# A change to a kernel

A Trainium2 kernel in raw Bass. Each change is traced through the code before it is run; then its result is given, and at the end why.

## The inputs

From the reference program:

~~~python
kernel_name = 'mk_decoder_postln_d1_seqx_r4_2f5ab5'
~~~

The reference program's inputs, by name, type and shape:

~~~text
x: float32 [8, 256, 256]
ctx_1024: float32 [8, 256, 256]
L0_attn_Wq: float32 [256, 256]
L0_attn_Wk: float32 [256, 256]
L0_attn_Wv: float32 [256, 256]
L0_attn_Wf: float32 [256, 256]
L0_attn_g_norm_w: float32 [64]
L0_attn_Wo: float32 [256, 256]
L0_xattn_W_Q: float32 [16, 256, 16]
L0_xattn_W_K: float32 [16, 256, 16]
L0_xattn_W_V: float32 [16, 256, 16]
L0_xattn_g_w: float32 [256, 256]
L0_xattn_g_b: float32 [256]
L0_xattn_out_w: float32 [256, 256]
L0_xattn_out_b: float32 [256]
L0_ffn_w1: float32 [256, 1024]
L0_ffn_b1: float32 [1024]
L0_ffn_w2: float32 [1024, 256]
L0_ffn_b2: float32 [256]
~~~

## The kernel

This version passes the check below. Parts that the changes do not touch are left out, as marked.

~~~python
import numpy as np
import concourse.bass as bass
from concourse import mybir
from concourse.alu_op_type import AluOpType as ALU
F32, F32R = mybir.dt.float32, mybir.dt.float32r
ACT = mybir.ActivationFunctionType
AX = mybir.AxisListType
B, T, D = 8, 256, 256
P = 128
NC = T // P
KK = D // P
HA, MA = 4, 64
HB, EB = 16, 16
F = 1024
NF = F // P
TT = 512
NT = B * T // TT
EPS = 1e-5
BIG = 1e30
PACK = T * KK
def decoder_kernel(nc, x_tok, x_feat, c_feat, wq, wk, wv, wf, gcol, wo, rq, rk, rv, gw, gb, ow, ob,
                   w1, b1, w2, b2, ident, mask, decay_w, rope, parity, state_mask, out):
    place = {}
    def sb(name, shape):
        place[name] = (nc.sbuf_base + 31) // 32 * 32
        return nc.alloc_sbuf_tensor(name, shape, F32)
    def over(name, shape, dtype, at, start=0):
        return nc.alloc_sbuf_tensor_at(name, shape, dtype, offset=place[at] + 4 * start)
    def sem(name):
        return nc.alloc_semaphore(name)
    def halves(ap):
        return ap.rearrange("p (c d) -> p c d", c=NC)
    W2 = sb("W2", [P, NF, D])
    Wq, Wk, Wv, Wf = (W2[:, 2 * n:2 * n + 2, :] for n in range(4))
    def split_weight(name, at, start=0):
        return (nc.alloc_sbuf_tensor(name + "h", [P, KK, D], F32R), over(name + "l", [P, KK, D], F32R, at, start))
    Wo, Gcol = sb("Wo", [P, KK, D]), sb("Gcol", [P, 1])
    RQ, RK, RV, GW, OW = (sb(n, [P, KK, D]) for n in ("RQ", "RK", "RV", "GW", "OW"))
    Wq2, Wk2, Wv2 = (split_weight(w, "W2", n * PACK) for n, w in enumerate(("Wq", "Wk", "Wv")))
    Wo2, RQ2, RK2, RV2, GW2, OW2 = (split_weight(w, w) for w in ("Wo", "RQ", "RK", "RV", "GW", "OW"))
    GB, OB, B2 = sb("GB", [P, D]), sb("OB", [P, D]), sb("B2", [P, D])
# ... lines 42 to 54 left out
    def split_tile(name, at=None):
        lower = over(name + "l", [P, KK, T], F32R, at) if at else nc.alloc_sbuf_tensor(name + "l", [P, KK, T], F32R)
        return nc.alloc_sbuf_tensor(name + "h", [P, KK, T], F32R), lower
    xTp, thq, thk = sb("xTp", [P, KK, T]), sb("thq", [P, PACK]), sb("thk", [P, PACK])
    xTp2 = split_tile("xTp", "xTp")
    kTs, qTs, vs = sb("kTs", [P, PACK]), sb("qTs", [P, PACK]), sb("vs", [P, PACK])
    work_a = sb("work_a", [P, 12 * PACK])
# ... lines 62 to 67 left out
    PT = Sm
    Hv = sb("Hv", [P, D])
    osq = lg
    on, onT = pa, split_tile("onT")
# ... lines 72 to 74 left out
    cT2 = split_tile("cT", "cT")
    x1b, x1T = sb("x1b", [P, NC, D]), split_tile("x1T")
    work_c = sb("work_c", [P, 10 * PACK])
    qc, qs, kc, ks = (work_c[:, n * PACK:(n + 1) * PACK] for n in range(4))
    qx, kx, vb = qc, kc, sb("vb", [P, D])
    Vp = work_b[:, 4 * PACK:].rearrange("p (a w) -> p a w", a=NC * KK)
    gz, gt = sb("gz", [P, PACK]), sb("gt", [P, PACK])
    gate = gt
    qxT = sb("qxT", [P, KK, P])
    qxP = work_c[:, 4 * PACK:6 * PACK].rearrange("p (g c a t) -> p g c a t", g=KK, c=NC, a=2)
    kxT = work_c[:, 6 * PACK:7 * PACK].rearrange("p (g c t) -> p g c t", g=KK, c=NC)
    St = sb("St", [P, KK, P])
    NR = 8
    RS = 3
    Sb = work_c[:, 7 * PACK:10 * PACK].rearrange("p (n x) -> p n x", n=RS)
    rsq = gz
    rvar, rr = sb("rvar", [P, NC * HB]), sb("rr", [P, NC * HB])
    rnm, rgT = sb("rnm", [P, PACK]), split_tile("rgT")
    rg = rnm
    yB, x2 = x1b, sb("x2", [P, NC, D])
    xT = [halves(qc), halves(qs)]
    az = kc, ks
    bnB, mvB, rsB = sb("bnB", [P, NC, 6]), sb("mvB", [P, NC, 2]), sb("rsB", [P, NC])
    W1 = sb("W1", [P, KK, F])
    W1h, W2h = over("W1h", [P, KK, F], F32R, "work_a"), over("W2h", [P, NF, D], F32R, "work_a", 4 * PACK)
    W1l, W2l = over("W1l", [P, KK, F], F32R, "W1"), over("W2l", [P, NF, D], F32R, "W2")
    x2Th, x2Tl = over("x2Th", [P, B, PACK], F32R, "work_b"), over("x2Tl", [P, B, PACK], F32R, "f_all")
    HR = 4
    hid = over("hid", [P, HR, TT], F32, "work_a", 8 * PACK)
    hidh, hidl = (over(name, [P, HR, TT], F32R, "work_c", n * HR * TT) for n, name in enumerate(("hidh", "hidl")))
    x2b = over("x2b", [P, 4, D], F32, "work_c", 8 * PACK)
    yF, xo = (over(name, [P, 4, D], F32, "work_b", (B + 2 * n) * PACK) for n, name in enumerate(("yF", "xo")))
    bnF, mvF, rsF = sb("bnF", [P, 4, 6]), sb("mvF", [P, 4, 2]), sb("rsF", [P, 4])
    bank = [nc.alloc_psum_tensor(f"bank{n}", [P, 512], F32) for n in range(8)]
    s_w_loop0, s_w_qkv, s_w_a, s_w_b, s_w_f = sem("w_loop0"), sem("w_qkv"), sem("w_a"), sem("w_b"), sem("w_f")
    s_xT = [sem("xT_even"), sem("xT_odd")]
    s_xTp = sem("xTp_in")
    s_xres, s_cT, s_out = sem("xres_in"), sem("cT_in"), sem("out_stored")
    s_half, s_wo, s_rvm, s_rv = sem("half"), sem("wo_scaled"), sem("rv_mean"), sem("rv_centred")
    s_pwh, s_pwl = sem("weights_upper"), sem("weights_lower")
    s_xph, s_xpl, s_cTh, s_cTl = sem("xTp_upper"), sem("xTp_lower"), sem("cT_upper"), sem("cT_lower")
    s_onTh, s_x1Th, s_rgTh = sem("onT_upper"), sem("x1T_upper"), sem("rgT_upper")
    s_Vp0 = sem("value_windows_cleared")
    s_qp, s_kp, s_vp, s_zp = sem("q_psum"), sem("k_psum"), sem("v_psum"), sem("z_psum")
    s_thq, s_thk, s_v, s_az, s_e = sem("q_tanh"), sem("k_tanh"), sem("v_kept"), sem("z_abs"), sem("z_exp")
    s_q, s_k, s_mz, s_ln, s_f = sem("q_kept"), sem("k_kept"), sem("z_min"), sem("z_ln"), sem("f_kept")
    s_ex, s_sg = sem("gate_exp"), sem("slot_gain")
    s_Ep, s_E01p, s_eq, s_ek, s_ex01 = sem("E_psum"), sem("E01_psum"), sem("e_query"), sem("e_key"), sem("e_next")
    s_kb, s_kb01 = sem("key_gain"), sem("key_gain_next")
    s_Sp, s_Sm = sem("S_psum"), sem("S_masked")
    s_kbTp, s_kbT = sem("kbT_psum"), sem("kbT")
    s_Lp, s_lg, s_mx, s_lc, s_pe = sem("L_psum"), sem("logits"), sem("logit_max"), sem("logits_shifted"), sem("p_exp")
    s_Z, s_zz, s_pa, s_paTp, s_paT = sem("p_sum"), sem("p_sum_sq"), sem("p_decayed"), sem("paT_psum"), sem("paT")
    s_PTp, s_PT, s_Hvp, s_Hv = sem("PT_psum"), sem("PT_masked"), sem("Hv_psum"), sem("Hv")
    s_Op, s_osq, s_ms, s_rn0, s_rn, s_on = sem("O_psum"), sem("O_sq"), sem("O_ms"), sem("rn_var"), sem("rn"), sem("O_normed")
    s_onTp, s_onT, s_Yp, s_yA = sem("onT_psum"), sem("onT"), sem("Y_psum"), sem("yA")
    s_bnA, s_mvA, s_rsA, s_x1 = sem("bnA"), sem("mvA"), sem("rsA"), sem("x1")
    s_va, s_zz2 = sem("varA_eps"), sem("Z2_eps")
    s_x1b, s_x1Tp, s_x1T = sem("x1_plus_bias"), sem("x1T_psum"), sem("x1T")
    s_bqp, s_bkp, s_bvp, s_bgp = sem("bq_psum"), sem("bk_psum"), sem("bv_psum"), sem("bg_psum")
    s_qcs, s_kcs, s_qx, s_kx, s_vb = sem("q_rope_parts"), sem("k_rope_parts"), sem("q_roped"), sem("k_roped"), sem("bv")
    s_gz, s_gt, s_gate = sem("gate_z"), sem("gate_tanh"), sem("gate")
    s_qxTp, s_kxTp, s_qxT, s_qxP, s_kxT = sem("qxT_psum"), sem("kxT_psum"), sem("qxT"), sem("qxP"), sem("kxT")
    s_Stp, s_St = sem("state_psum"), sem("state")
    s_Sbp, s_Sb, s_ret = sem("ret_scores_psum"), sem("ret_scores"), sem("ret_group_summed")
    s_rsq, s_rvar, s_rr0, s_rr, s_rnm, s_rg = sem("ret_sq"), sem("ret_var"), sem("ret_var_eps"), sem("ret_rstd"), sem("ret_normed"), sem("ret_gated")
    s_rgTp, s_rgT, s_Y2p, s_yB = sem("rgT_psum"), sem("rgT"), sem("Y2_psum"), sem("yB")
    s_bnB, s_mvB, s_rsB, s_x2, s_x2k = sem("bnB"), sem("mvB"), sem("rsB"), sem("x2"), sem("x2_kept")
    s_vb2 = sem("varB_eps")
# ... lines 144 to 150 left out
    def logit_bank(n):
        return bank[(7, 4)[n % 2]]
    def heads(ap, h):
        return ap.rearrange("p (g e) -> p g e", g=NC * h)
    def per_head(stat, h, e):
        return stat.unsqueeze(2).to_broadcast([P, NC * h, e])
    def after(eng, semaphore, count):
        if not isinstance(count, int) or count > 0:
            eng.wait_ge(semaphore, count)
    def rows(count):
        return min(count, B) if isinstance(count, int) else count
    def quarters(ap, n):
        return ap.rearrange("p (h t) -> p h t", h=n)
    mask_two = Mask.ap().rearrange("p a t -> p (a t)").unsqueeze(1).to_broadcast([P, 2, 2 * P])
    causal_two = Mask[:, 0, :].unsqueeze(1).to_broadcast([P, 2, P])
    causal_four = Mask[:, 0, :].unsqueeze(1).to_broadcast([P, 4, P])
    def wide(b, c, hh):
        o = c * D + hh * MA
        return bank[b][:, o:o + P]
    def used(b):
        return bank[b].ap().rearrange("p (q m) -> p q m", q=4)[:, :, 0:MA]
    def packed(ap):
        return ap.rearrange("p (q m) -> p q m", q=4)
    def both_chunks(row_bias):
        return row_bias.unsqueeze(1).to_broadcast([P, NC, D])
    def swapped(ap):
        return ap.rearrange("p (n two) -> p n two", two=2)[:, :, ::-1]
    block = nc.Block()
    with block:
        @block.sync
        def _(sp):
            sp.dma_start(Wf, wf).then_inc(s_w_loop0, 16)
            def load_xT(n):
                if n >= 2:
                    sp.wait_ge(s_zp, n - 1)
                sp.dma_start(xT[n % 2][:], x_feat[n]).then_inc(s_xT[n % 2], 16)
            load_xT(0)
            load_xT(1)
            sp.dma_start(xTp[:], x_feat[0]).then_inc(s_xTp, 16)
            for w, src in ((Wv, wv), (Wq, wq), (Wk, wk)):
                sp.dma_start(w, src).then_inc(s_w_qkv, 16)
            load_xT(2)
            load_xT(3)
            for w, src in ((DecayW, decay_w), (Mask, mask), (Ident, ident), (Wo, wo), (Gcol, gcol)):
                sp.dma_start(w[:], src).then_inc(s_w_a, 16)
            sp.dma_start(xres[:], x_tok[0]).then_inc(s_xres, 16)
            sp.dma_start(cT[:], c_feat[0]).then_inc(s_cT, 16)
            sp.wait_ge(s_kp, 1)
            sp.dma_start(xTp[:], x_feat[1]).then_inc(s_xTp, 16)
            for w, src in ((RV, rv), (OW, ow), (RQ, rq), (RK, rk), (GW, gw), (GB, gb), (OB, ob),
                           (Rope, rope), (Parity, parity), (StateMask, state_mask)):
                sp.dma_start(w[:], src).then_inc(s_w_b, 16)
            for n in range(4, B):
                load_xT(n)
            for w, src in ((W1, w1), (B1, b1), (B2, b2)):
                sp.dma_start(w[:], src).then_inc(s_w_f, 16)
            def load_rows(i):
                sp.wait_ge(s_kp, i)
                sp.dma_start(xTp[:], x_feat[i]).then_inc(s_xTp, 16)
                sp.wait_ge(s_yA, i - 1)
                sp.dma_start(xres[:], x_tok[i - 1]).then_inc(s_xres, 16)
                sp.wait_ge(s_bvp, i - 1)
                sp.dma_start(cT[:], c_feat[i - 1]).then_inc(s_cT, 16)
            with sp.Fori(2, B) as i:
                load_rows(i)
            sp.wait_ge(s_yA, B - 1)
            sp.dma_start(xres[:], x_tok[B - 1]).then_inc(s_xres, 16)
            sp.wait_ge(s_bvp, B - 1)
            sp.dma_start(cT[:], c_feat[B - 1]).then_inc(s_cT, 16)
            sp.wait_ge(s_kp, B)
            sp.dma_start(W2[:], w2).then_inc(s_w_f, 16)
            with sp.Fori(0, NT) as n:
                sp.wait_ge(s_xo, 4 * n + 4)
                sp.dma_start(out[n], xo[:]).then_inc(s_out, 16)
            sp.wait_ge(s_out, 16 * NT)
        @block.tensor
        def _(pe):
            mm, tr = nc.tensor.matmul, nc.tensor.transpose
            def forget(n):
                pe.wait_ge(s_xT[n % 2], 16 * (n // 2 + 1))
                if n >= 2:
                    pe.wait_ge(s_mz, n - 1)
                    pe.wait_ge(s_az, n - 1)
                for c in range(NC):
                    for kk in range(KK):
                        last = mm(logit_bank(n)[:, c * D:(c + 1) * D], xT[n % 2][:, kk, c * P:(c + 1) * P], Wf[:, kk, :],
                                  start=kk == 0, stop=kk == KK - 1)
                last.then_inc(s_zp, 1)
            pe.wait_ge(s_w_loop0, 16)
            forget(0)
            forget(1)
            def three_passes(a, b):
                return [(u, w, kk) for kk in range(KK) for u, w in ((a[0], b[0]), (a[0], b[1]), (a[1], b[0]))]
            def p_v(i):
                pe.wait_ge(s_xpl, i + 1)
                after(pe, s_Sb, NR * (i - 2) + 6)
                project(bank[6], xTp2, Wv2, s_vp)
            def p_qk(i, b, w, done, n):
                after(pe, s_Sb, NR * (i - 2) + n)
                for g in range(KK):
                    for m, (w_part, x_part, kk) in enumerate(three_passes(w, xTp2)):
                        last = mm(bank[b][:, g * T:(g + 1) * T], w_part[:, kk, g * P:(g + 1) * P], x_part[:, kk, :],
                                  start=m == 0, stop=m == 3 * KK - 1)
                last.then_inc(done, 1)
            def a_decay(i):
                pe.wait_ge(s_f, i + 1)
                after(pe, s_on, 2 * i)
                mm(bank[0][:, 0:D], DecayW[:, 0, :], f_all[:, i, 0:D], start=True, stop=True)
                mm(bank[0][:, D:2 * D], DecayW[:, 0, :], f_all[:, i, D:2 * D], start=True, stop=True).then_inc(s_Ep, 1)
                mm(bank[1][:, 0:D], DecayW[:, 1, :], f_all[:, i, 0:D], start=True, stop=False)
                mm(bank[1][:, 0:D], DecayW[:, 2, :], f_all[:, i, D:2 * D], start=False, stop=True).then_inc(s_E01p, 1)
            def a_scores(i):
                pe.wait_ge(s_k, i + 1)
                pe.wait_ge(s_q, i + 1)
                after(pe, s_onT, i)
                after(pe, s_yA, i)
                for g in range(KK):
                    for hh in range(2):
                        r = slice(64 * hh, 64 * hh + 64)
                        last = mm(bank[2 + hh][:, g * T:(g + 1) * T], kTs[r, g * T:g * T + P], qTs[r, g * T:(g + 1) * T],
                                  start=True, stop=True)
                last.then_inc(s_Sp, 1)
                pe.wait_ge(s_ek, i + 1)
                pe.wait_ge(s_ex01, i + 1)
                for g in range(KK):
                    for hh in range(2):
                        r = slice(64 * hh, 64 * hh + 64)
                        last = mm(bank[hh][:, g * P:(g + 1) * P], kTs[r, g * T + P:(g + 1) * T],
                                  qTs[r, g * T + P:(g + 1) * T], start=True, stop=True)
                last.then_inc(s_Sp, 1)
            def transposes(dst, src, ready, count, done, chunk_major=True):
                pe.wait_ge(ready, count)
                for g in range(KK):
                    for c in range(NC):
                        o = (g * NC + c) * P
                        i = c * D + g * P if chunk_major else o
                        last = tr(dst[:, o:o + P], src[:, i:i + P], Ident[:])
                last.then_inc(done, 1)
            def a_kbT(i):
                pe.wait_ge(s_Sm, 4 * i + 4)
                transposes(bank[0], kb, s_kb, i + 1, s_kbTp)
# ... lines 292 to 302 left out
            def a_paT(i):
                after(pe, s_kxT, i)
                transposes(bank[1], pa, s_pa, i + 1, s_paTp, chunk_major=False)
            def a_weights(i):
# ... lines 307 to 313 left out
                last.then_inc(s_PTp, 1)
            def a_state(i):
                pe.wait_ge(s_kbT, i + 1)
                pe.wait_ge(s_v, i + 1)
                for g in range(KK):
                    last = mm(bank[0][:, g * P:(g + 1) * P], kb01[:, g * P:(g + 1) * P], vs[:, g * P:(g + 1) * P],
                              start=True, stop=True)
                last.then_inc(s_Hvp, 1)
# ... lines 322 to 333 left out
            def project(dst, srcT, w, done):
                for c in range(NC):
                    for m, (x_part, w_part, kk) in enumerate(three_passes(srcT, w)):
                        last = mm(dst[:, c * D:(c + 1) * D], x_part[:, kk, c * P:(c + 1) * P], w_part[:, kk, :],
                                  start=m == 0, stop=m == 3 * KK - 1)
                last.then_inc(done, 1)
            def a_onT(i):
                transposes(bank[2], on, s_on, 2 * i + 2, s_onTp, chunk_major=False)
            def a_project(i):
                pe.wait_ge(s_onT, i + 1)
                pe.wait_ge(s_pwl, 4)
                project(bank[3], onT, Wo2, s_Yp)
            def b_k(i):
                pe.wait_ge(s_cTl, i + 1)
                pe.wait_ge(s_v, rows(i + 2))
                project(bank[6], cT2, RK2, s_bkp)
            def b_x1T(i):
                pe.wait_ge(s_k, rows(i + 2))
                transposes(bank[5], x1.ap().rearrange("p c d -> p (c d)"), s_x1, NC * (i + 1), s_x1Tp)
            def b_qg(i):
                pe.wait_ge(s_x1T, i + 1)
                project(bank[5], x1T, RQ2, s_bqp)
                pe.wait_ge(s_kcs, i + 1)
                project(bank[6], x1T, GW2, s_bgp)
            def b_v(i):
                after(pe, s_rnm, i)
                project(bank[7], cT2, RV2, s_bvp)
            def b_kxT(i):
                transposes(bank[1], kx, s_kx, i + 1, s_kxTp)
            def b_qxT(i):
                transposes(bank[5], qx, s_qx, i + 1, s_qxTp)
            def b_state(i):
                pe.wait_ge(s_vb, i + 1)
                for g in range(KK):
                    last = mm(bank[7][:, g * P:(g + 1) * P], kx[:, g * P:(g + 1) * P], vb[:, g * P:(g + 1) * P],
                              start=True, stop=True)
                last.then_inc(s_Stp, 1)
# ... lines 371 to 383 left out
            def b_sum(i, n):
                c, j = n // 4, n % 4
                pe.wait_ge(s_Sb, NR * i + n + 1)
                if n == 0:
                    pe.wait_ge(s_St, i + 1)
                    for g in range(KK):
                        mm(bank[7][:, D + g * P:D + (g + 1) * P], qxT[:, g, :], St[:, g, :], start=g == 0, stop=False,
                           skip_group_check=True)
                for g in range(KK):
                    for par in range(2):
                        h = 2 * j + par
                        last = mm(bank[7][:, c * D + g * P:c * D + (g + 1) * P],
                                  Sb[:, n % RS, (2 * g + par) * P:(2 * g + par + 1) * P],
                                  Vp[:, c * KK + g, h * P:(h + 1) * P], start=False, stop=True, skip_group_check=True)
                last.then_inc(s_ret, 1)
            def b_rgT(i, b=4):
                pe.wait_ge(s_q, rows(i + 3))
                transposes(bank[b], rg, s_rg, i + 1, s_rgTp)
            def b_project(i, b=4):
                pe.wait_ge(s_rgT, i + 1)
                project(bank[b], rgT, OW2, s_Y2p)
            def b_x2T(i, b=0):
                pe.wait_ge(s_Hv, rows(i + 3))
                transposes(bank[b], x2.ap().rearrange("p c d -> p (c d)"), s_x2, NC * (i + 1), s_x2Tp)
            def step(p, a, b, c, gates=False):
                if a is not None:
                    a_decay(a)
                    a_scores(a)
                if gates:
                    forget(2)
                if b is not None:
                    b_x1T(b)
                    b_k(b)
                if a is not None:
                    a_kbT(a)
                if gates:
                    forget(3)
                if a is not None:
                    a_logits(a)
                if gates:
                    forget(4)
                    forget(5)
                if b is not None:
                    b_kxT(b)
                if c is not None:
                    b_rgT(c)
                if b is not None:
                    b_qg(b)
                    b_v(b)
                if c is not None:
                    b_project(c)
                if b is not None:
                    b_qxT(b)
                if a is not None:
                    a_state(a)
                if b is not None:
                    b_state(b)
                if a is not None:
                    a_paT(a)
                if b is not None:
                    for n in range(RS):
                        b_scores(b, n)
                    b_sum(b, 0)
                    b_scores(b, 3)
                if c is not None:
                    b_x2T(c)
                if a is not None:
                    a_weights(a)
                if gates:
                    forget(6)
                if b is not None:
                    b_sum(b, 1)
                    b_scores(b, 4)
                    b_sum(b, 2)
                if a is not None:
                    a_out(a)
                if b is not None:
                    b_scores(b, 5)
                    b_sum(b, 3)
                    b_scores(b, 6)
                    b_sum(b, 4)
                    b_scores(b, 7)
                    b_sum(b, 5)
                if gates:
                    forget(7)
                    pe.wait_ge(s_mz, B)
                    pe.wait_ge(s_az, B)
                if p is not None:
                    p_v(p)
                if a is not None:
                    a_onT(a)
                if b is not None:
                    b_sum(b, 6)
                if p is not None:
                    p_qk(p, 4, Wq2, s_qp, 7)
                if a is not None:
                    a_project(a)
                if b is not None:
                    b_sum(b, 7)
                if p is not None:
                    p_qk(p, 5, Wk2, s_kp, 8)
            pe.wait_ge(s_az, 2)
            pe.wait_ge(s_mz, 2)
            pe.wait_ge(s_pwl, 3)
            step(0, None, None, None)
            pe.wait_ge(s_w_a, 5 * 16)
            step(1, 0, None, None, gates=True)
            pe.wait_ge(s_pwl, 9)
            step(2, 1, 0, None)
            with pe.Fori(3, B) as i:
                step(i, i - 1, i - 2, i - 3)
            step(None, B - 1, B - 2, B - 3)
            step(None, None, B - 1, B - 2)
            xh, xl = (x.rearrange("p (n r) x -> p n r x", r=2) for x in (x2Th, x2Tl))
            def ffn_up(n, f):
                passes = [(w, x, kk) for kk in range(KK) for w, x in ((W1h, xh), (W1h, xl), (W1l, xh))]
                for m, (w, x, kk) in enumerate(passes):
                    last = mm(bank[f % HR].ap().rearrange("p (r t) -> p r t", r=2), w[:, kk, f * P:(f + 1) * P],
                              x[:, n, :, kk * T:(kk + 1) * T],
                              start=m == 0, stop=m == len(passes) - 1)
                last.then_inc(s_hp, 1)
            def ffn_down(n, f):
                pe.wait_ge(s_hl, NF * n + f + 1)
                if f == 0:
                    after(pe, s_yF, 4 * n)
                for t in range(4):
                    for m, (h, w) in enumerate(((hidh, W2h), (hidh, W2l), (hidl, W2h))):
                        last = mm(bank[4 + t // 2][:, (t % 2) * D:(t % 2 + 1) * D], h[:, f % HR, t * P:(t + 1) * P], w[:, f, :],
                                  start=f == 0 and t % 2 == 0 and m == 0, stop=f == NF - 1 and m == 2, skip_group_check=True)
                last.then_inc(s_hused, 1)
            def ffn(n, last_row=None):
                pe.wait_ge(s_xl, 2 * n + 2)
                for f in range(3):
                    ffn_up(n, f)
                for f in range(NF):
                    if f + 3 < NF:
                        if f + 3 >= 4:
                            pe.wait_ge(s_h, NF * n + f)
                        ffn_up(n, f + 3)
                    ffn_down(n, f)
                    if last_row is not None and f == 2:
                        b_rgT(last_row, 6)
                    if last_row is not None and f == 4:
                        b_project(last_row, 6)
                    if last_row is not None and f == 7:
                        b_x2T(last_row, 7)
            pe.wait_ge(s_wl, 2)
            pe.wait_ge(s_x2T, B - 1)
            ffn(0, last_row=B - 1)
            with pe.Fori(1, NT) as n:
                ffn(n)
        @block.scalar
        def _(act):
            activation = nc.scalar.activation
            def split_upper(dst, src, done):
                activation(dst, src, ACT.Copy).then_inc(done, 1)
            def forget(n):
                act.wait_ge(s_zp, n + 1)
                if n >= 2:
                    act.wait_ge(s_e, n - 1)
                activation(az[n % 2], logit_bank(n)[:], ACT.Abs).then_inc(s_az, 1)
                act.wait_ge(s_az, n + 1)
                activation(e_all[:, n, :], az[n % 2], ACT.Exp, scale=-1.0).then_inc(s_e, 1)
            def forget_ln(n0, n1):
                act.wait_ge(s_e, n1)
                activation(e_all[:, n0:n1, :], e_all[:, n0:n1, :], ACT.Ln, bias=1.0).then_inc(s_ln, n1 - n0)
            forget(0)
            forget(1)
            forget_ln(0, 2)
            act.wait_ge(s_w_qkv, 3 * 16)
            for w2, w in ((Wv2, Wv), (Wq2, Wq), (Wk2, Wk)):
                split_upper(w2[0][:], w, s_pwh)
            act.wait_ge(s_xTp, 16)
            split_upper(xTp2[0][:], xTp[:], s_xph)
            def split_c(i):
                act.wait_ge(s_cT, 16 * (i + 1))
                split_upper(cT2[0][:], cT[:], s_cTh)
            def p_split(i):
                if isinstance(i, int) and i == 0:
                    return
                act.wait_ge(s_xTp, 16 * (i + 1))
                split_upper(xTp2[0][:], xTp[:], s_xph)
            def p_v(i):
                act.wait_ge(s_vp, i + 1)
                after(act, s_Op, i)
                activation(vs[:], bank[6][:], ACT.Copy).then_inc(s_v, 1)
            def p_tanh(i, b, ready, th, done, used_by):
                act.wait_ge(ready, i + 1)
                after(act, used_by, i)
                activation(th[:], bank[b][:], ACT.Tanh, scale=0.5).then_inc(done, 1)
            def a_gains(i):
                act.wait_ge(s_f, i + 1)
                after(act, s_kb, i)
                after(act, s_kb01, i)
                activation(ex[:], f_all[:, i, :], ACT.Exp, scale=0.125).then_inc(s_ex, 1)
                act.wait_ge(s_Ep, i + 1)
                after(act, s_pa, i)
                activation(eq.rearrange("p (g c x) -> p c g x", g=KK, c=NC),
                           bank[0].ap().rearrange("p (c g x) -> p c g x", g=KK, c=NC), ACT.Exp).then_inc(s_eq, 1)
                activation(ek[:], bank[0][:], ACT.Exp, scale=-1.0).then_inc(s_ek, 1)
                act.wait_ge(s_E01p, i + 1)
                activation(ex01[:], bank[1][:, 0:D], ACT.Exp).then_inc(s_ex01, 1)
            def a_kbT(i):
                act.wait_ge(s_kbTp, i + 1)
                after(act, s_PTp, i)
                activation(kbT.rearrange("p g c t -> p (g c t)"), bank[0][:], ACT.Copy).then_inc(s_kbT, 1)
            def a_exp(i):
                act.wait_ge(s_lc, i + 1)
                after(act, s_onTp, i)
                activation(pe_x[:], lg[:], ACT.Exp, scale=1.0 / 32.0).then_inc(s_pe, 1)
            def a_state(i):
                act.wait_ge(s_Hvp, i + 1)
                after(act, s_Op, i)
                for hh in range(2):
                    r = slice(64 * hh, 64 * hh + 64)
                    last = activation(Hv[r, :].rearrange("p (g m) -> p g m", g=KK)[:, :, 64 * hh:64 * hh + 64],
                                      bank[0][r, 0:D].rearrange("p (g m) -> p g m", g=KK)[:, :, 64 * hh:64 * hh + 64], ACT.Copy)
                last.then_inc(s_Hv, 1)
            def a_paT(i):
                act.wait_ge(s_paTp, i + 1)
                activation(paT.rearrange("p g c t -> p (g c t)"), bank[1][:], ACT.Copy).then_inc(s_paT, 1)
            def a_square(i):
                act.wait_ge(s_Op, i + 1)
                after(act, s_ms, i)
                for g in range(KK):
                    activation(packed(osq[:, g * D:(g + 1) * D]), used(g), ACT.Square).then_inc(s_osq, 1)
            def a_onT(i):
                act.wait_ge(s_onTp, i + 1)
                after(act, s_Yp, i)
                split_upper(onT[0].ap().rearrange("p k t -> p (k t)"), bank[2][:], s_onTh)
            def b_x1T(i):
                act.wait_ge(s_x1Tp, i + 1)
                after(act, s_bgp, i)
                split_upper(x1T[0].ap().rearrange("p k t -> p (k t)"), bank[5][:], s_x1Th)
            def b_v(i):
                act.wait_ge(s_bvp, i + 1)
                after(act, s_ret, NR * i)
                activation(vb[:], bank[7][:, 0:D], ACT.Copy)
                activation(Vp.rearrange("p a (h w) -> p a h w", w=P + EB)[:, :, :, 0:EB],
                           bank[7].ap().rearrange("p (a h e) -> p a h e", a=NC * KK, e=EB), ACT.Copy).then_inc(s_vb, 1)
            def b_gate(i):
                act.wait_ge(s_gz, i + 1)
                after(act, s_rg, i)
                activation(gt[:], gz[:], ACT.Tanh, scale=0.5).then_inc(s_gt, 1)
            def b_kxT(i):
                act.wait_ge(s_kxTp, i + 1)
                activation(kxT.rearrange("p g c t -> p (g c t)"), bank[1][:], ACT.Copy).then_inc(s_kxT, 1)
            def b_qxT(i):
                act.wait_ge(s_qxTp, i + 1)
                qp = bank[5].ap().rearrange("p (g c t) -> p (g c) t", g=KK, c=NC)
                for par in range(2):
                    activation(qxP[:, :, :, par, :].rearrange("p g c t -> p (g c) t"), qp, ACT.Copy,
                               scale=Parity[:, par:par + 1])
                activation(qxT[:], bank[5].ap().rearrange("p (g c t) -> p g c t", g=KK, c=NC)[:, :, 1, :],
                           ACT.Copy).then_inc(s_qxP, 1)
            def b_square(i):
                act.wait_ge(s_ret, NR * (i + 1))
                act.wait_ge(s_gate, i + 1)
                activation(rsq[:], bank[7][:], ACT.Square).then_inc(s_rsq, 1)
            def b_rgT(i, b=4):
                act.wait_ge(s_rgTp, i + 1)
                after(act, s_Y2p, i)
                split_upper(rgT[0].ap().rearrange("p k t -> p (k t)"), bank[b][:], s_rgTh)
            def b_x2T(i, b=0):
                act.wait_ge(s_x2Tp, i + 1)
                activation(x2T_all[:, i, :], bank[b][:], ACT.Copy).then_inc(s_x2T, 1)
            def split_weights():
                act.wait_ge(s_wo, 1)
                act.wait_ge(s_w_b, 10 * 16)
                act.wait_ge(s_rv, 1)
                for w2, w in ((Wo2, Wo), (RK2, RK), (RQ2, RQ), (GW2, GW), (RV2, RV), (OW2, OW)):
                    split_upper(w2[0][:], w[:], s_pwh)
            def split_ffn_weights():
                act.wait_ge(s_w_f, 4 * 16)
                act.wait_ge(s_Yp, B)
                split_upper(W1h[:], W1[:], s_wh)
                split_upper(W2h[:], W2[:], s_wh)
            def step(p, a, b, c, setup=False, ffn_weights=False):
                if a is not None:
                    a_gains(a)
                if setup:
                    forget(2)
                if b is not None:
                    b_x1T(b)
                if a is not None:
                    a_kbT(a)
                if setup:
                    forget(3)
                if b is not None:
                    b_kxT(b)
                if c is not None:
                    b_rgT(c)
                if a is not None:
                    a_exp(a)
                if setup:
                    forget(4)
                    forget(5)
                if b is not None:
                    b_v(b)
                    b_gate(b)
                    b_qxT(b)
                if a is not None:
                    a_state(a)
                    a_paT(a)
                if setup:
                    forget(6)
                    split_weights()
                if ffn_weights:
                    split_ffn_weights()
                if c is not None:
                    b_x2T(c)
                if p is not None:
                    p_split(p)
                if a is not None:
                    split_c(a)
                    a_square(a)
                if setup:
                    forget(7)
                    forget_ln(2, B)
                if p is not None:
                    p_v(p)
                if a is not None:
                    a_onT(a)
                if p is not None:
                    p_tanh(p, 4, s_qp, thq, s_thq, s_q)
                if b is not None:
                    b_square(b)
                if p is not None:
                    p_tanh(p, 5, s_kp, thk, s_thk, s_k)
# ... lines 713 to 721 left out
            def split_x2(n):
                for r in range(2):
                    act.wait_ge(s_x2T, 2 * n + r + 1)
                    split_upper(x2Th[:, 2 * n + r, :], x2T_all[:, 2 * n + r, :], s_xh)
            def ffn(n, last_row=None):
                for f in range(NF):
                    if last_row is not None and f == 6:
                        b_rgT(last_row, 6)
                    if f == 5 and not (isinstance(n, int) and n == NT - 1):
                        split_x2(n + 1)
                    act.wait_ge(s_hp, NF * n + f + 1)
                    after(act, s_hl, NF * n + f + 1 - HR)
                    activation(hid[:, f % HR, :], bank[f % HR][:], ACT.Gelu, bias=B1[:, f:f + 1]).then_inc(s_h, 1)
                    act.wait_ge(s_h, NF * n + f + 1)
                    after(act, s_hused, NF * n + f + 1 - HR)
                    activation(hidh[:, f % HR, :], hid[:, f % HR, :], ACT.Copy).then_inc(s_hh, 1)
                if last_row is not None:
                    b_x2T(last_row, 7)
            act.wait_ge(s_ret, NR * B)
            act.wait_ge(s_qcs, B)
            split_x2(0)
            ffn(0, last_row=B - 1)
            with act.Fori(1, NT - 1) as n:
                ffn(n)
            ffn(NT - 1)
        @block.vector
        def _(dve):
            v = nc.vector
            def split_lower(dst, src, upper, ready, count, done):
                dve.wait_ge(ready, count)
                v.tensor_tensor(dst, src, upper.bitcast(F32), ALU.subtract).then_inc(done, 1)
            def split_bank(parts, b, ready, i, done):
                split_lower(parts[1].ap().rearrange("p k t -> p (k t)"), bank[b][:],
                            parts[0].ap().rearrange("p k t -> p (k t)"), ready, i + 1, done)
            def forget(n):
                dve.wait_ge(s_az, n + 1)
                v.tensor_scalar(f_all[:, n, :], logit_bank(n)[:], 0.0, None, ALU.min).then_inc(s_mz, 1)
            def p_swish(i, b, th, ready, dst, done):
                dve.wait_ge(ready, i + 1)
                after(dve, s_Sp, 2 * i)
                v.scalar_tensor_tensor(dst[:], th[:], 1.0, bank[b][:], ALU.add, ALU.mult).then_inc(done, 1)
            for tile, value in ((Hv, 0.0), (Half, -0.5), (One, 1.0), (Eps, EPS), (EpsA, MA * EPS), (EpsB, EB * EPS)):
                dve.memset(tile[:], value).then_inc(s_half, 1)
            forget(0)
            forget(1)
            dve.wait_ge(s_mz, 2)
            dve.wait_ge(s_ln, 2)
            v.tensor_tensor(f_all[:, 0:2, :], f_all[:, 0:2, :], e_all[:, 0:2, :], ALU.subtract).then_inc(s_f, 2)
            for n, (w2, w) in enumerate(((Wv2, Wv), (Wq2, Wq), (Wk2, Wk))):
                split_lower(w2[1][:], w, w2[0][:], s_pwh, n + 1, s_pwl)
            def layer_norm_stats(i, y, bn, mv, s_y, s_bn, s_mv, tiles, counts=1):
                dve.wait_ge(s_y, counts * (i + 1))
                for c in range(tiles):
                    v.bn_stats(bn[:, c, :], y[:, c, :]).then_inc(s_bn, 1)
                for c in range(tiles):
                    dve.wait_ge(s_bn, tiles * i + c + 1)
                    dve.nop(nofuse=True)
                    v.bn_aggr(mv[:, c, :], bn[:, c, :]).then_inc(s_mv, 1)
            def layer_norm_apply(i, y, mv, rs, s_rs, tiles, dst, s_dst):
                dve.wait_ge(s_rs, i + 1)
                for c in range(tiles):
                    v.tensor_scalar(dst[:, c, :], y[:, c, :], mv[:, c, 0:1], rs[:, c:c + 1], ALU.subtract, ALU.mult)\
                        .then_inc(s_dst, 1)
            def a_keys(i):
                dve.wait_ge(s_ex, i + 1)
                v.tensor_scalar(ex[:], ex[:], -1.0, 1.0, ALU.mult, ALU.add).then_inc(s_sg, 1)
                dve.wait_ge(s_ek, i + 1)
                dve.wait_ge(s_sg, i + 1)
                after(dve, s_Lp, i)
                v.scalar_tensor_tensor(kb[:], ek[:], BIG, ex[:], ALU.min, ALU.mult).then_inc(s_kb, 1)
                dve.wait_ge(s_ex01, i + 1)
                after(dve, s_Hvp, i)
                v.tensor_tensor(kb01[:], ex01[:], ex[:, 0:D], ALU.mult).then_inc(s_kb01, 1)
            def a_mask(i):
                after(dve, s_Op, i)
                for n, b in enumerate((2, 3)):
                    dve.wait_ge(s_Sp, 2 * i + 1)
                    v.tensor_tensor(quarters(Sm[:, n, :], 2), quarters(bank[b][:], 2), mask_two, ALU.mult).then_inc(s_Sm, 1)
                for hh in range(2):
                    dve.wait_ge(s_Sp, 2 * i + 2)
                    v.tensor_tensor(quarters(Sm[:, 2, hh * T:(hh + 1) * T], 2), quarters(bank[hh][:, 0:T], 2), causal_two,
                                    ALU.mult).then_inc(s_Sm, 1)
            def a_softmax(i):
                dve.wait_ge(s_Lp, i + 1)
# ... lines 806 to 813 left out
            def a_sum(i):
                dve.wait_ge(s_pe, i + 1)
                after(dve, s_zz, i)
                v.tensor_reduce(Zs[:], heads(pe_x[:], HA), AX.X, ALU.add).then_inc(s_Z, 1)
                dve.wait_ge(s_Z, i + 1)
                v.scalar_tensor_tensor(pa[:], eq[:], BIG, pe_x[:], ALU.min, ALU.mult).then_inc(s_pa, 1)
            def a_weights(i):
                for hh in range(2):
                    dve.wait_ge(s_PTp, i + 1)
                    v.tensor_tensor(quarters(PT[:, hh, :], 4), quarters(bank[2 + hh][:], 4), causal_four, ALU.mult).then_inc(s_PT, 1)
            def a_norm(i):
                dve.wait_ge(s_osq, 2 * i + 2)
                after(dve, s_rn0, i)
                v.tensor_reduce(ms[:], heads(osq[:], HA), AX.X, ALU.add).then_inc(s_ms, 1)
            def a_normed(i):
                dve.wait_ge(s_rn, i + 1)
                dve.wait_ge(s_paTp, i + 1)
                for g in range(KK):
                    v.tensor_tensor(packed(on[:, g * D:(g + 1) * D]), used(g),
                                    rn[:, 4 * g:4 * g + 4].unsqueeze(2).to_broadcast([P, 4, MA]), ALU.mult).then_inc(s_on, 1)
# ... lines 834 to 839 left out
            def a_x1(i):
                after(dve, s_x1b, i)
                layer_norm_apply(i, yA, mvA, rsA, s_rsA, NC, x1, s_x1)
            def b_rope(i, src, s_ready, c_out, s_out, kind, s_done, *s_used):
                dve.wait_ge(s_ready, i + 1)
                for s in s_used:
                    after(dve, s, i)
                v.tensor_tensor(c_out, bank[src][:], Rope[:, 2 * kind].rearrange("p c d -> p (c d)"), ALU.mult)
                v.tensor_tensor(s_out.rearrange("p (n two) -> p n two", two=2), swapped(bank[src][:]),
                                Rope[:, 2 * kind + 1].rearrange("p c (n two) -> p (c n) two", two=2), ALU.mult)\
                    .then_inc(s_done, 1)
            def b_gate(i):
                dve.wait_ge(s_bgp, i + 1)
                v.tensor_tensor(halves(gz[:]), halves(bank[6][:]), both_chunks(GB[:]), ALU.add).then_inc(s_gz, 1)
            def b_gate2(i):
                dve.wait_ge(s_gt, i + 1)
                v.scalar_tensor_tensor(gate[:], gt[:], 1.0, gz[:], ALU.add, ALU.mult).then_inc(s_gate, 1)
            def b_state(i):
                dve.wait_ge(s_Stp, i + 1)
                v.tensor_tensor(St.ap().rearrange("p g d -> p (g d)"), bank[7][:, 0:D],
                                StateMask.ap().rearrange("p g d -> p (g d)"), ALU.mult).then_inc(s_St, 1)
            def b_mask(i, n):
                dve.wait_ge(s_Sbp, NR * i + n + 1)
                if n >= RS:
                    dve.wait_ge(s_ret, NR * i + n - RS + 1)
                v.tensor_tensor(quarters(Sb[:, n % RS, :], 4), quarters(bank[4 + n % RS][:], 4), causal_four, ALU.mult).then_inc(s_Sb, 1)
            def b_norm(i):
                dve.wait_ge(s_rsq, i + 1)
                after(dve, s_rr0, i)
                v.tensor_reduce(rvar[:], heads(rsq[:], HB), AX.X, ALU.add).then_inc(s_rvar, 1)
# ... lines 870 to 881 left out
            def b_x2(i):
                after(dve, s_x2k, i)
                after(dve, s_x2Tp, i)
                layer_norm_apply(i, yB, mvB, rsB, s_rsB, NC, x2, s_x2)
            def scale_weights():
                dve.wait_ge(s_w_a, 5 * 16)
                v.tensor_scalar(Wo[:], Wo[:], Gcol[:, 0:1], MA ** 0.5, ALU.mult, ALU.mult).then_inc(s_wo, 1)
                dve.wait_ge(s_w_b, 10 * 16)
                v.tensor_scalar(OW[:], OW[:], 0.5 * EB ** 0.5, None, ALU.mult)
                rv_heads = RV.ap().rearrange("p k (h e) -> p (k h) e", e=EB)
# ... lines 892 to 897 left out
            def split_weights():
                for n, (w2, w) in enumerate(((Wo2, Wo), (RK2, RK), (RQ2, RQ), (GW2, GW), (RV2, RV), (OW2, OW))):
                    split_lower(w2[1][:], w[:], w2[0][:], s_pwh, n + 4, s_pwl)
            def step(p, a, b, c, setup=False):
                if a is not None:
# ... lines 903 to 974 left out
            def split_x2(n):
                for r in range(2):
                    split_lower(x2Tl[:, 2 * n + r, :], x2T_all[:, 2 * n + r, :], x2Th[:, 2 * n + r, :],
                                s_xh, 2 * n + r + 1, s_xl)
            def ffn(n, last_row=None):
                first, last = (isinstance(n, int) and n == m for m in (0, NT - 1))
                for f in range(NF):
                    if f == 2 and not first:
                        layer_norm_stats(n - 1, yF, bnF, mvF, s_yF, s_bnF, s_mvF, 4, counts=4)
                    if f == 4 and not first:
                        layer_norm_apply(n - 1, yF, mvF, rsF, s_rsF, 4, xo, s_xo)
                    if f == 2 and last_row is not None:
                        b_gated(last_row)
                    if f == 6 and last_row is not None:
                        split_bank(rgT, 6, s_rgTh, last_row, s_rgT)
                    if f == 6 and not last:
                        split_x2(n + 1)
                    after(dve, s_hused, NF * n + f + 1 - HR)
                    split_lower(hidl[:, f % HR, :], hid[:, f % HR, :], hidh[:, f % HR, :], s_hh, NF * n + f + 1, s_hl)
                if last_row is not None:
                    b_residual(last_row, 6)
# ... lines 996 to 1011 left out
        def _(pool):
            g = nc.gpsimd
            def rstd(dst, var, eps, n, s_mid, s_done, i):
                g.tensor_tensor(dst, var, eps[:].to_broadcast([P, n]), ALU.add).then_inc(s_mid, 1)
                pool.wait_ge(s_mid, i + 1)
                g.tensor_tensor(dst, dst, Half[:, 0:n], ALU.pow).then_inc(s_done, 1)
            def split_lower(dst, src, upper, ready, count, done):
                pool.wait_ge(ready, count)
                g.tensor_tensor(dst[:], src[:], upper[:].bitcast(F32), ALU.subtract).then_inc(done, 1)
            def a_decayed(i):
                pool.wait_ge(s_Z, i + 1)
                g.tensor_tensor(zz[:], Zs[:], Zs[:], ALU.mult).then_inc(s_zz, 1)
# ... lines 1024 to 1032 left out
            def a_rstd(i):
                pool.wait_ge(s_mvA, NC * (i + 1))
                after(pool, s_x1, NC * i)
                rstd(rsA[:], mvA[:, :, 1], Eps, NC, s_va, s_rsA, i)
            def b_bias(i):
                pool.wait_ge(s_x1, NC * (i + 1))
                after(pool, s_x2, NC * i)
                g.tensor_tensor(x1b[:], x1[:], both_chunks(OB[:]), ALU.add).then_inc(s_x1b, 1)
            def b_rope_k(i):
                pool.wait_ge(s_kcs, i + 1)
                g.tensor_tensor(kx[:], kc[:], ks[:], ALU.add).then_inc(s_kx, 1)
            def b_rope_q(i):
                pool.wait_ge(s_qcs, i + 1)
                g.tensor_tensor(qx[:], qc[:], qs[:], ALU.add).then_inc(s_qx, 1)
            def b_norm(i):
                pool.wait_ge(s_rvar, i + 1)
                after(pool, s_rnm, i)
                rstd(rr[:], rvar[:], EpsB, NC * HB, s_rr0, s_rr, i)
# ... lines 1051 to 1056 left out
            def step(p, a, b, c, ffn_weights=False):
                if b is not None:
                    b_rope_k(b)
                    b_rope_q(b)
                if c is not None:
                    b_rstd(c)
                if b is not None:
                    b_bias(b)
                if p is not None:
                    split_lower(xTp2[1], xTp, xTp2[0], s_xph, p + 1, s_xpl)
                if a is not None:
                    split_lower(cT2[1], cT, cT2[0], s_cTh, a + 1, s_cTl)
                    a_decayed(a)
                    a_norm(a)
                    a_rstd(a)
                if ffn_weights:
                    split_lower(W1l, W1, W1h, s_wh, 1, s_wl)
                    split_lower(W2l, W2, W2h, s_wh, 2, s_wl)
                if b is not None:
                    b_norm(b)
# ... lines 1077 to 1079 left out
            step(1, 0, None, None)
            pool.wait_ge(s_mz, B)
            pool.wait_ge(s_ln, B)
            g.tensor_tensor(f_all[:, 2:B, :], f_all[:, 2:B, :], e_all[:, 2:B, :], ALU.subtract).then_inc(s_f, B - 2)
            pool.wait_ge(s_w_b, 10 * 16)
            step(2, 1, 0, None)
            with pool.Fori(3, B) as i:
# ... lines 1087 to 1089 left out
            def ffn(n):
                pool.wait_ge(s_x2k, 2 * n + 2)
                after(pool, s_yF, 4 * n)
                for r in range(2):
                    last = g.tensor_tensor(x2b[:, 2 * r:2 * r + 2, :], halves(x2_all[:, 2 * n + r, :]), both_chunks(B2[:]), ALU.add)
                last.then_inc(s_x2b, 1)
            def ffn_rstd(n):
                pool.wait_ge(s_mvF, 4 * (n + 1))
                rstd(rsF[:], mvF[:, :, 1], Eps, 4, s_vf, s_rsF, n)
# ... lines 1099 to 1105 left out
def shape_constants():
# ... lines 1107 to 1109 left out
    mid = P // 2 - 1
    src, tok = s[:, None], s[None, :]
    own = ((src > mid) & (src <= tok)).astype(np.float32) - ((src <= mid) & (src > tok)).astype(np.float32)
    later = (src > tok).astype(np.float32)
    nxt = (src <= mid).astype(np.float32) * np.ones((P, P), np.float32)
    decay_w = np.stack([own, later, nxt], axis=1) / np.float32(8.0)
    f32 = np.float32
# ... lines 1117 to 1139 left out
def kernel(x, ctx_1024, L0_attn_Wq, L0_attn_Wk, L0_attn_Wv, L0_attn_Wf, L0_attn_g_norm_w, L0_attn_Wo,
# ... lines 1141 to 1144 left out
    def tokens(a):
        return a.reshape(B, NC, P, D).transpose(0, 2, 1, 3)
    def features(a):
        return a.transpose(0, 2, 1).reshape(B, KK, P, T).transpose(0, 2, 1, 3)
    def weight(w):
        return w.reshape(w.shape[0] // P, P, w.shape[1]).transpose(1, 0, 2)
    def head_weight(w):
        return weight(w.transpose(1, 0, 2).reshape(D, D))
    def row(b):
        return np.broadcast_to(b[None, :], (P, D))
    arrays = dict(
        x_tok=tokens(x), x_feat=features(x), c_feat=features(ctx_1024),
        wq=weight(L0_attn_Wq), wk=weight(L0_attn_Wk), wv=weight(L0_attn_Wv), wf=weight(L0_attn_Wf),
        gcol=np.concatenate([L0_attn_g_norm_w] * 2)[:, None], wo=weight(L0_attn_Wo),
        rq=head_weight(L0_xattn_W_Q), rk=head_weight(L0_xattn_W_K), rv=head_weight(L0_xattn_W_V),
        gw=weight(L0_xattn_g_w.transpose(1, 0)), gb=row(L0_xattn_g_b),
        ow=weight(L0_xattn_out_w.transpose(1, 0)), ob=row(L0_xattn_out_b),
        w1=weight(L0_ffn_w1), b1=L0_ffn_b1.reshape(NF, P).transpose(1, 0), w2=weight(L0_ffn_w2), b2=row(L0_ffn_b2),
        **shape_constants())
    nc = bacc.Bacc("TRN2", target_bir_lowering=False, num_devices=1)
    ins, feed = {}, {}
    for name, a in arrays.items():
        a = np.ascontiguousarray(a)
        feed[f"in_{name}"] = a
        ins[name] = nc.dram_tensor(f"in_{name}", a.shape, mybir.dt.from_np(a.dtype), kind="ExternalInput").ap()
    out = nc.dram_tensor("out_rows", (NT, P, 4, D), F32, kind="ExternalOutput").ap()
# ... lines 1171 to 1175 left out
~~~

## The check

Each version is built for the chip and then run in the instruction-level simulator with its race detector on. The run must end, and the outputs must be finite and agree with the reference within bounds. A version can fail by a data race, a semaphore race, a deadlock, NaN or inf, wrong values, a read of memory that it has not written, or a refusal by the build. The simulator fills memory that was never written with NaN and refuses most reads of bytes that still belong to an earlier tile.

## Change 1, to the kernel above

~~~diff
--- before.py
+++ after.py
@@ -106,7 +106,7 @@
     yF, xo = (over(name, [P, 4, D], F32, "work_b", (B + 2 * n) * PACK) for n, name in enumerate(("yF", "xo")))
     bnF, mvF, rsF = sb("bnF", [P, 4, 6]), sb("mvF", [P, 4, 2]), sb("rsF", [P, 4])
     bank = [nc.alloc_psum_tensor(f"bank{n}", [P, 512], F32) for n in range(8)]
-    s_w_loop0, s_w_qkv, s_w_a, s_w_b, s_w_f = sem("w_loop0"), sem("w_qkv"), sem("w_a"), sem("w_b"), sem("w_f")
+    s_w_loop0, s_w_v, s_w_qk, s_w_a, s_w_b, s_w_f = sem("w_loop0"), sem("w_v"), sem("w_qk"), sem("w_a"), sem("w_b"), sem("w_f")
     s_xT = [sem("xT_even"), sem("xT_odd")]
     s_xTp = sem("xTp_in")
     s_xres, s_cT, s_out = sem("xres_in"), sem("cT_in"), sem("out_stored")
@@ -187,8 +187,9 @@
             load_xT(0)
             load_xT(1)
             sp.dma_start(xTp[:], x_feat[0]).then_inc(s_xTp, 16)
-            for w, src in ((Wv, wv), (Wq, wq), (Wk, wk)):
-                sp.dma_start(w, src).then_inc(s_w_qkv, 16)
+            sp.dma_start(Wv, wv).then_inc(s_w_v, 16)
+            for w, src in ((Wq, wq), (Wk, wk)):
+                sp.dma_start(w, src).then_inc(s_w_qk, 16)
             load_xT(2)
             load_xT(3)
             for w, src in ((DecayW, decay_w), (Mask, mask), (Ident, ident), (Wo, wo), (Gcol, gcol)):
@@ -246,6 +247,10 @@
                 after(pe, s_Sb, NR * (i - 2) + 6)
                 project(bank[6], xTp2, Wv2, s_vp)
             def p_qk(i, b, w, done, n):
+                if isinstance(i, int) and i == 0:
+                    pe.wait_ge(s_az, 2)
+                    pe.wait_ge(s_mz, 2)
+                    pe.wait_ge(s_pwl, 3)
                 after(pe, s_Sb, NR * (i - 2) + n)
                 for g in range(KK):
                     for m, (w_part, x_part, kk) in enumerate(three_passes(w, xTp2)):
@@ -430,12 +435,12 @@
                 if b is not None:
                     b_qg(b)
                     b_v(b)
+                if a is not None:
+                    a_state(a)
+                if b is not None:
+                    b_qxT(b)
                 if c is not None:
                     b_project(c)
-                if b is not None:
-                    b_qxT(b)
-                if a is not None:
-                    a_state(a)
                 if b is not None:
                     b_state(b)
                 if a is not None:
@@ -482,9 +487,7 @@
                     b_sum(b, 7)
                 if p is not None:
                     p_qk(p, 5, Wk2, s_kp, 8)
-            pe.wait_ge(s_az, 2)
-            pe.wait_ge(s_mz, 2)
-            pe.wait_ge(s_pwl, 3)
+            pe.wait_ge(s_pwl, 1)
             step(0, None, None, None)
             pe.wait_ge(s_w_a, 5 * 16)
             step(1, 0, None, None, gates=True)
@@ -548,13 +551,15 @@
                 act.wait_ge(s_e, n1)
                 activation(e_all[:, n0:n1, :], e_all[:, n0:n1, :], ACT.Ln, bias=1.0).then_inc(s_ln, n1 - n0)
             forget(0)
+            act.wait_ge(s_xTp, 16)
+            split_upper(xTp2[0][:], xTp[:], s_xph)
+            act.wait_ge(s_w_v, 16)
+            split_upper(Wv2[0][:], Wv, s_pwh)
             forget(1)
             forget_ln(0, 2)
-            act.wait_ge(s_w_qkv, 3 * 16)
-            for w2, w in ((Wv2, Wv), (Wq2, Wq), (Wk2, Wk)):
+            act.wait_ge(s_w_qk, 2 * 16)
+            for w2, w in ((Wq2, Wq), (Wk2, Wk)):
                 split_upper(w2[0][:], w, s_pwh)
-            act.wait_ge(s_xTp, 16)
-            split_upper(xTp2[0][:], xTp[:], s_xph)
             def split_c(i):
                 act.wait_ge(s_cT, 16 * (i + 1))
                 split_upper(cT2[0][:], cT[:], s_cTh)
@@ -763,12 +768,13 @@
             for tile, value in ((Hv, 0.0), (Half, -0.5), (One, 1.0), (Eps, EPS), (EpsA, MA * EPS), (EpsB, EB * EPS)):
                 dve.memset(tile[:], value).then_inc(s_half, 1)
             forget(0)
+            split_lower(Wv2[1][:], Wv, Wv2[0][:], s_pwh, 1, s_pwl)
             forget(1)
             dve.wait_ge(s_mz, 2)
             dve.wait_ge(s_ln, 2)
             v.tensor_tensor(f_all[:, 0:2, :], f_all[:, 0:2, :], e_all[:, 0:2, :], ALU.subtract).then_inc(s_f, 2)
-            for n, (w2, w) in enumerate(((Wv2, Wv), (Wq2, Wq), (Wk2, Wk))):
-                split_lower(w2[1][:], w, w2[0][:], s_pwh, n + 1, s_pwl)
+            for n, (w2, w) in enumerate(((Wq2, Wq), (Wk2, Wk))):
+                split_lower(w2[1][:], w, w2[0][:], s_pwh, n + 2, s_pwl)
             def layer_norm_stats(i, y, bn, mv, s_y, s_bn, s_mv, tiles, counts=1):
                 dve.wait_ge(s_y, counts * (i + 1))
                 for c in range(tiles):
~~~

### Trace

1. The hunks, in order.
   - Semaphores: `s_w_qkv` is replaced by `s_w_v` and `s_w_qk`.
   - SP: the Wv DMA raises `s_w_v` by 16, and Wq and Wk each raise `s_w_qk` by 16.
   - PE `p_qk`: for the Python integer 0 it waits `s_az` 2, `s_mz` 2, `s_pwl` 3. Banks 4 and 5.
   - PE `step`: the order after `b_v(b)` becomes `a_state(a)`, `b_qxT(b)`, `b_project(c)`, where it was project, qxT, state. Banks 0, 5, 4.
   - PE before `step(0)`: three waits become `s_pwl` 1.
   - ACT prologue: the xTp and Wv upper splits move between `forget(0)` and `forget(1)`; Wq and Wk follow `forget_ln(0, 2)`.
   - DVE prologue: the Wv lower split moves between the forgets; Wq and Wk use `n + 2`.

2. Semaphores and the weight loads. Does any printed line still use `s_w_qkv`? The ACT wait was its only printed waiter, and it is gone. `s_w_v` is met by one DMA at 16. `s_w_qk` is waited at `2 * 16`, the full sum of its two DMAs, so partial completions cannot satisfy it; the Trainium skill's DMA page says only the full count shows that all the data landed. The printed `sem(...)` calls number about 124, and the cut list adds perhaps twenty, so one more stays below the 256 on the core, of which some are reserved.

3. Counts of `s_pwh` and `s_pwl`. ACT raises `s_pwh` at Wv (1), Wq (2), Wk (3), then in `split_weights` at 4 to 9. DVE waits 1 for Wv, then `n + 2` = 2 and 3, then `n + 4` = 4 to 9. `s_pwl` becomes 1, 2, 3 for Wv, Wq, Wk. Each number still names its weight. PE waits at 4 (`a_project`) and 9 (before `step(2)`), which keep their meaning.

4. Addresses of the early Wv split. Wv is `W2[:, 4:6, :]`, elements 1024 to 1535; its lower tile is placed at `n * PACK` with n = 2, also 1024. DVE writes in place after `s_pwh` 1, so ACT has finished reading Wv. ACT waited `s_w_v` 16 first, which orders the DMA before both. Wf occupies elements 1536 to 2047 and is untouched, so PE's `forget(1)` reading Wf does not meet this write.

5. The early xTp split. ACT waits `s_xTp` 16 and raises `s_xph` to 1. Pool's `split_lower(xTp2[1], xTp, xTp2[0], s_xph, p + 1, s_xpl)` writes over xTp afterwards. The next DMA into xTp waits `s_kp` 1, which comes after PE has read both parts. Can the second DMA confuse the wait for 16? It is issued only after `s_kp` 1, which needs the result of that ACT split. Closed. Pool's call of `step(0)` lies in left-out lines, unchanged.

6. Prologue progress. SP issues Wf, xT 0, xT 1, xTp, Wv, Wq, Wk with no wait; `load_xT(2)` waits `s_zp` 1 only after these. ACT: `forget(0)` needs `s_zp` 1, then the DMAs, then `s_zp` 2. DVE: `s_az` 1, `s_pwh` 1, `s_az` 2. PE: `forget(0)`, `forget(1)` wait only for xT and Wf. Does ACT wait on DVE here? No: `forget(n)` waits `s_zp`, `s_az` and, for n of 2 or more, `s_e`. No cycle.

7. PE at `step(0)`. With `s_pwl` 1, PE may enter `p_v(0)` while DVE still works on `forget(1)`. `p_v` waits `s_xpl` 1 and projects into `bank[6]`; `logit_bank` is 7 for even n and 4 for odd n, so bank 6 has no reader then. Wv2's upper part is covered through `s_pwh` to `s_pwl`. The following `p_qk(0, 4, Wq2, ...)` writes bank 4, which held `forget(1)`. Its readers are ACT Abs (`s_az` 2) and DVE min (`s_mz` 2), and both waits now stand in `p_qk`. `s_pwl` 3 covers Wq and Wk. For i = 1, 2 and the loop register the new waits are skipped, harmless because PE has already met them. The bank 7 readers are waited for by `forget(2)` itself.

8. ACT after the splits. `p_v(0)` evacuates bank 6 after `s_vp` 1; this comes later in ACT's program than the Wq and Wk splits, which PE needs only in `p_qk`. PE's `p_v` does not depend on ACT's evacuation, so nothing circles. DVE's f subtraction waits `s_ln` 2, which ACT reaches before `s_w_qk`.

9. `a_state` moved ahead. The waits that formerly stood before it on PE were `s_rgT` and `s_qx`. Did either protect its operands? It waits `s_kbT` i+1 (bank 0 evacuated by ACT) and `s_v` i+1. `kb01` has no wait of its own in `a_state`; in the printed lines it rests on DVE order through `s_Sm` or `s_kb`, and DVE's `step` is left out, as is `a_logits`. But in `step(1, 0, None, None)` neither b nor c exists, so those two waits never stood before `a_state`, and that step is now in the same order. In step 2 and later, `a_kbT` still precedes it with its `s_Sm` 4i+4 and `s_kb` waits.

10. `a_state` output. It writes bank 0 columns 0 to 255; the next bank 0 writer, `b_x2T(c)`, waits `s_Hv` at `rows(c + 3)` = a + 1. ACT reads Hv's bank after `s_Hvp`. DVE overwrites `kb01` after `s_Hvp` i. An earlier matmul only brings these forward.

11. `b_qxT` ahead of `b_project`. It waits `s_qx`: Pool's add after `s_qcs`, which DVE raises once it has read bank 5. Bank 5 is therefore free. `b_project(c)` writes bank 4 after `s_rgT`, so both readers of the transposed bank 4 are finished (ACT upper through `s_rgTh`, DVE lower). `b_scores(b, n)` on bank 4 still follows `b_project` on PE. For the loop at i = 3: a = 2, b = 1, c = 0, `s_rgT` 1, `s_qx` 2.

12. Could the reorder deadlock? PE now waits for `s_qx` before it gives `s_Y2p`. Pool's order is `b_rope_k`, `b_rope_q`, then `b_rstd(c)`, so Pool needs no Y2 before qx. ACT reaches `b_qxT` without `s_Y2p` of this row: `b_rgT(c)` waits only for count c. DVE would close a cycle only if `b_residual(c)` preceded `b_rope` for q in its `step`. Those lines are left out; nothing printed shows that order. Pool putting both ropes before the row-c statistics matches the opposite order. `s_rgT` formerly preceded qxT on PE, so the lower split of rgT cannot need qxT.

13. `a_state` in the ACT queue: ACT's `a_state` follows its `b_qxT`, and PE now supplies Hv before qxT. Both are single fills of separate banks with no reuse until ACT drains them. The final step (None, None, B-1, B-2) skips `a_state` and runs qxT then project; the last row's project is in `ffn`, unchanged.

14. Weighing. No printed line gives an unordered access, a miscounted wait or a cycle. The riskiest new access is PE's bank 4 write in `p_qk(0)`, closed by `pe.wait_ge(s_az, 2)` and `pe.wait_ge(s_mz, 2)` placed in it. The remaining doubt is DVE's unseen order between the q rope and `b_residual(c)`, which would show as a hang. The forecast is a pass.

Verdict before the run: it passes the check (chance of passing: 85 in 100).

### Result

The version passed the check.

## Why change 1 passed

A near version failed with a semaphore race:

~~~text
SemaphoreRace: Activation (I-1837) waits for semaphore $101 w_qkv >= 16, which can be met by SP (I-79) (incremented it to 16) and also by SP (I-81) (incremented it to 48): on hardware the wait may pass after either.
~~~

From that version to this one:

~~~diff
--- before.py
+++ after.py
@@ -107,5 +107,5 @@
     bnF, mvF, rsF = sb("bnF", [P, 4, 6]), sb("mvF", [P, 4, 2]), sb("rsF", [P, 4])
     bank = [nc.alloc_psum_tensor(f"bank{n}", [P, 512], F32) for n in range(8)]
-    s_w_loop0, s_w_qkv, s_w_a, s_w_b, s_w_f = sem("w_loop0"), sem("w_qkv"), sem("w_a"), sem("w_b"), sem("w_f")
+    s_w_loop0, s_w_v, s_w_qk, s_w_a, s_w_b, s_w_f = sem("w_loop0"), sem("w_v"), sem("w_qk"), sem("w_a"), sem("w_b"), sem("w_f")
     s_xT = [sem("xT_even"), sem("xT_odd")]
     s_xTp = sem("xTp_in")
@@ -188,6 +188,7 @@
             load_xT(1)
             sp.dma_start(xTp[:], x_feat[0]).then_inc(s_xTp, 16)
-            for w, src in ((Wv, wv), (Wq, wq), (Wk, wk)):
-                sp.dma_start(w, src).then_inc(s_w_qkv, 16)
+            sp.dma_start(Wv, wv).then_inc(s_w_v, 16)
+            for w, src in ((Wq, wq), (Wk, wk)):
+                sp.dma_start(w, src).then_inc(s_w_qk, 16)
             load_xT(2)
             load_xT(3)
@@ -553,9 +554,9 @@
             act.wait_ge(s_xTp, 16)
             split_upper(xTp2[0][:], xTp[:], s_xph)
-            act.wait_ge(s_w_qkv, 16)
+            act.wait_ge(s_w_v, 16)
             split_upper(Wv2[0][:], Wv, s_pwh)
             forget(1)
             forget_ln(0, 2)
-            act.wait_ge(s_w_qkv, 3 * 16)
+            act.wait_ge(s_w_qk, 2 * 16)
             for w2, w in ((Wq2, Wq), (Wk2, Wk)):
                 split_upper(w2[0][:], w, s_pwh)
~~~

ACT now splits Wv before Wq and Wk are needed, so it waits for one of three DMAs that SP issues back to back. The near version did this with `act.wait_ge(s_w_qkv, 16)` on a semaphore that all three raise. The message says the wait at 16 can be met by I-79 (to 16) and also by I-81 (to 48); these are likely the Wv and Wk loads, though it does not name tiles.

The rule comes from the message and from the Trainium skill's DMA page: in-flight DMAs sharing a semaphore can fill a partial count with each other's engine completions, so 16 need not mean that Wv has landed. The kernel before the change was protected by `act.wait_ge(s_w_qkv, 3 * 16)`, the full sum.

Here `sp.dma_start(Wv, wv).then_inc(s_w_v, 16)` is the only increment of `s_w_v`, and `act.wait_ge(s_w_qk, 2 * 16)` takes the full sum of the other two. The early `act.wait_ge(s_xTp, 16)` is safe because the next xTp load follows `sp.wait_ge(s_kp, 1)`. PE's earlier start is closed by the `s_az`, `s_mz` and `s_pwl` waits now in `p_qk`. A chip run of this version: not run.

The trace in hindsight. The forecast was right. Step 2 decided it: one DMA for `s_w_v`, the full 32 for `s_w_qk`; step 5 closed the like question for `s_xTp`.

Step 9 is false in "through s_Sm or s_kb": `a_keys` raises `s_kb` on the write of `kb`, before `kb01` is issued, so `s_kb` cannot cover it; of the two only `s_Sm` could, if `a_mask` follows `a_keys`.

Step 10 is false in "the next bank 0 writer, b_x2T(c)" for `step(2, 1, 0, None)`: c is None, so `b_x2T` is not called; the next is likely `a_out`, left out.

Steps 9, 11 and 12 rest on DVE's left-out `step`. The pass settles, for the simulator, step 12's doubt about a hang.

To carry over. When a wait for several DMAs on one semaphore is split so that a consumer starts after the first, check that the early wait is on a semaphore no other in-flight DMA raises, or that later DMAs are ordered after the wait or after the increments it counts.
